# A change to a kernel

A Trainium2 kernel in raw Bass. Each change is traced through the code before it is run; then its result is given, and at the end why.

## The inputs

From the reference program:

~~~python
kernel_name = 'mk_prb_d1_jaxref_r4_01b6f6'
~~~

The reference program's inputs, by name, type and shape:

~~~text
L0_attn_X: float32 [8, 1024, 256]
L0_attn_W_Q: float32 [8, 256, 32]
L0_attn_W_K: float32 [8, 256, 32]
L0_attn_W_V: float32 [8, 256, 32]
L0_attn_W_G: float32 [256, 256]
L0_attn_W_O: float32 [256, 256]
L0_attn_gn_weight: float32 [256]
L0_attn_gn_bias: float32 [256]
L0_ffn_w_gate: float32 [704, 256]
L0_ffn_w_up: float32 [704, 256]
L0_ffn_w_down: float32 [256, 704]
~~~

## The kernel

This version passes the check below. Parts that the changes do not touch are left out, as marked.

~~~python
import math
from contextlib import ExitStack
import numpy as np
import concourse.bass as bass
from concourse import mybir
F32 = mybir.dt.float32
F16 = mybir.dt.float16
BF16 = mybir.dt.bfloat16
F32R = mybir.dt.float32r
ALU = mybir.AluOpType
ACT = mybir.ActivationFunctionType
AX_X = mybir.AxisListType.X
P = 128
B, S, D = 8, 1024, 256
H, HD = 8, 32
G = 2
HG = H // G
F = 704
FH = F // 2
CHUNKS = S // P
TILES = B * CHUNKS
KD = D // P
KF = -(-F // P)
FL = F - (KF - 1) * P
NW = 2 * F // P
BLOCK = 16
UNROLL = 4
EPS = 1e-5
SCALE_BASE = 128
GROW = 2.0**22 * 16 / 15
LEAST = 2.0**22 * (1 + 2.0**-7)
DOWN = 1 - 2.0**-23
def tables():
# ... lines 34 to 55 left out
    causal = np.tile((np.arange(P)[None, :] >= np.arange(P)[:, None])[:, None, :], (1, HG, 1))
    keep = np.tile(np.arange(TILES + 1)[None, :] % CHUNKS != 0, (P, 1))
    return dict(
        cos=cos, sin=sin, move=move.reshape(P, G * P), causal=causal.reshape(P, HG * P), keep=keep,
        ident=np.eye(P),
    )
def block_kernel(nc, x, w_q, w_k, w_v, w_g, w_o, gn_w, gn_b, w_gate, w_up, w_down, cos_d, sin_d,
# ... lines 63 to 65 left out
    with ExitStack() as ctx:
        def sb(name, shape, dt=F32):
            return ctx.enter_context(nc.sbuf_tensor(name, shape, dt))
        def sem(name):
            return ctx.enter_context(nc.semaphore(name))
        per_tile = {}
        def stage(name, ops=1):
            made = sem(name)
            per_tile[name] = ops
            return made
        def upto(name, n, ops=None):
            return n * per_tile[name] + (per_tile[name] if ops is None else ops)
        w_qkvg = sb("w_qkvg", [P, KD, 4 * D])
        w_out = sb("w_out", [P, KD, D])
        w_qkvg_hi = sb("w_qkvg_hi", [P, KD, 4 * D], F32R)
        w_qkvg_lo = sb("w_qkvg_lo", [P, KD, 4 * D], F32R)
        w_gu_hi = sb("w_gu_hi", [P, KD, 2 * F], F32R)
        w_gu_lo = sb("w_gu_lo", [P, KD, 2 * F], F32R)
        w_dn_hi = sb("w_dn_hi", [P, KF, D], F32R)
        w_dn_lo = sb("w_dn_lo", [P, KF, D], F32R)
        gnw = sb("gnw", [P, D])
        gnb = sb("gnb", [P, D])
# ... lines 88 to 92 left out
        ident = sb("ident", [P, P])
# ... lines 94 to 98 left out
        NBW = (NW * D + KD * F) // BLOCK
# ... lines 100 to 106 left out
        xn = sb("xn", [P, 2, D])
# ... lines 108 to 113 left out
        xq = sb("xq", [P, 2, D])
        xT = sb("xT", [P, 2 * KD, P])
        xT_hi = sb("xT_hi", [P, 2 * KD, P], F32R)
        xT_lo = sb("xT_lo", [P, 2 * KD, P], F32R)
# ... lines 118 to 120 left out
        val = sb("val", [P, 2, D])
        gate = sb("gate", [P, D])
        gate_w = sb("gate_w", [P, 2, D])
        gate_b = sb("gate_b", [P, 2, D])
        kT = sb("kT", [P, G, P])
        qT = sb("qT", [P, G, P])
        q_diag = sb("q_diag", [P, G, HG, P])
# ... lines 128 to 136 left out
        zT = sb("zT", [P, KD, P])
# ... lines 138 to 147 left out
        hT_hi = sb("hT_hi", [P, KF, P], F32R)
        hT_lo = sb("hT_lo", [P, KF, P], F32R)
        y_out = sb("y_out", [P, 2, D])
        bank = [ctx.enter_context(nc.psum_tensor(f"bank{i}", [P, 512], F32)) for i in range(8)]
        b_xT = b_zT = bank[0]
        b_qkT = b_kv = b_move = bank[1]
        b_qk = bank[2]
        b_s = [bank[2], bank[6]]
        b_vg = b_y = bank[3]
# ... lines 157 to 159 left out
        b_out = bank[7]
        w_landed = sem("w_landed")
        c_landed = sem("c_landed")
# ... lines 163 to 171 left out
        x_quant = stage("x_quant", 8)
# ... lines 173 to 176 left out
        centred = stage("centred", 3)
        normed = stage("normed", 5)
# ... lines 179 to 183 left out
        gates = stage("gates", 2)
        gn_rstd = stage("gn_rstd")
        h_divided = stage("h_divided")
        xT_low = stage("xT_low")
        hT_low = stage("hT_low", 2)
        v_copy = stage("v_copy")
        gate_silu = stage("gate_silu")
        silus = stage("silus", 2)
        qk_copy = stage("qk_copy", 2 + HG)
        z_copy = stage("z_copy")
        hT_copy = stage("hT_copy", 4)
        state_copy = stage("state_copy", HG)
        xT_copy = stage("xT_copy", 2)
# ... lines 197 to 199 left out
        x_turned = stage("x_turned")
        qk_ready = stage("qk_ready")
        vg_ready = stage("vg_ready")
        gu_ready = stage("gu_ready", 2)
# ... lines 204 to 206 left out
        s_ready = stage("s_ready", 2)
        kv_ready = stage("kv_ready")
        y_ready = stage("y_ready")
        moved = stage("moved")
        out_ready = stage("out_ready")
        def steps(eng, step):
            for i in range(-2, FIRST):
                step(i, i % UNROLL)
            steady = (TILES - 3 - FIRST) // UNROLL * UNROLL
            with eng.Fori(0, steady // UNROLL) as turn:
                for k in range(FIRST, FIRST + UNROLL):
                    step(turn * UNROLL + k, k % UNROLL, inside=True)
            for i in range(steady + FIRST, TILES + 1):
                step(i, i % UNROLL)
        def exists(n, inside):
            return inside or 0 <= n < TILES
        def blocks(ap):
            return ap.rearrange("p (b k) -> p b k", k=BLOCK)
        def heads(ap):
            return ap.rearrange("p (h d) -> p h d", d=HD)
        def pairs(ap):
            return ap.rearrange("p (n t) -> p n t", t=2)
        def spread(ap, k=BLOCK):
            return ap.unsqueeze(2).broadcast_to([P, ap.shape[1], k])
# ... lines 231 to 245 left out
        def _(sp):
            gate_tiles, rest = divmod(F, P)
            raw_gu = raw[:, 0:NW * D].rearrange("p (j d) -> p j d", d=D)
            sp.dma_start(raw_gu[:, 0:gate_tiles, :],
                         w_gate[0:gate_tiles * P, :].rearrange("(j p) d -> p j d", p=P)).then_inc(w_landed, 16)
            sp.dma_start(raw_gu[0:rest, gate_tiles, :], w_gate[gate_tiles * P:F, :]).then_inc(w_landed, 16)
            sp.dma_start(raw_gu[rest:P, gate_tiles, :], w_up[0:P - rest, :]).then_inc(w_landed, 16)
            sp.dma_start(raw_gu[:, gate_tiles + 1:NW, :],
                         w_up[P - rest:F, :].rearrange("(j p) d -> p j d", p=P)).then_inc(w_landed, 16)
            sp.dma_start(raw[:, NW * D:].rearrange("p (j f) -> p j f", f=F),
                         w_down.rearrange("(j p) f -> p j f", p=P)).then_inc(w_landed, 16)
            def load(n, slot, inside):
                if inside or n >= UNROLL:
                    sp.wait_ge(summed, upto("summed", n - UNROLL))
                if inside or n >= 1:
                    sp.wait_ge(loaded, upto("loaded", n - 1))
                sp.dma_start(x_in[:, slot, :], x_t[bass.ds(n * P, P), :]).then_inc(loaded, 16)
            def step(i, u, inside=False):
                if not inside and i == -2:
                    for n in range(3):
                        load(n, n, False)
                if exists(i - 1, inside):
                    sp.wait_ge(summed, upto("summed", i - 1))
                    if inside or i - 1 >= 1:
                        sp.wait_ge(stored, upto("stored", i - 2))
                    sp.dma_start(out_t[bass.ds((i - 1) * P, P), :], y_out[:, (u - 1) % 2, :]).then_inc(stored, 16)
                if inside or 0 <= i < TILES - 3:
                    load(i + 3, (u + 3) % UNROLL, inside)
            steps(sp, step)
            sp.wait_ge(stored, upto("stored", TILES - 1))
        @block.gpsimd
        def _(pool):
            pool.memset(q_diag[:], 0.0).then_inc(cleared, 1)
            pool.memset(state[:], 0.0).then_inc(cleared, 1)
            pool.memset(power[:], -0.5).then_inc(cleared, 1)
            pool.wait_ge(cleared, 3)
            def step(i, u, inside=False):
                if exists(i - 1, inside):
                    pool.wait_ge(h_quant, upto("h_quant", i - 1, 4))
                    pool.tensor_tensor(blocks(h_quot[:]), blocks(h[:, (u - 1) % 2, :]), spread(h_inv[:]),
                                       ALU.mult).then_inc(h_divided, 1)
                if exists(i, inside):
                    pool.wait_ge(rope, upto("rope", i))
                    if inside or i >= 2:
                        pool.wait_ge(kv_ready, upto("kv_ready", i - 2))
                    pool.tensor_tensor(qk[:, u % 2, :], qk_cos[:], qk_sin[:], ALU.add).then_inc(rope_add, 1)
                if exists(i - 1, inside):
                    pool.wait_ge(normed, upto("normed", i - 1, 2))
                    pool.tensor_tensor(y_rstd[:], y_var[:], power[:], ALU.pow).then_inc(gn_rstd, 1)
                if exists(i + 2, inside):
                    pool.wait_ge(norm, upto("norm", i + 2, 3))
                    pool.tensor_tensor(rstd[:], var_eps[:], power[:, 0:1], ALU.pow).then_inc(x_rstd, 1)
                if exists(i, inside):
                    pool.wait_ge(gate_silu, upto("gate_silu", i))
                    if not inside and i == 0:
                        pool.wait_ge(c_landed, 16 * CONSTS)
                    if inside or i >= 2:
                        pool.wait_ge(normed, upto("normed", i - 2))
                    pool.tensor_tensor(gate_w[:, u % 2, :], gate[:], gnw[:], ALU.mult).then_inc(gates, 1)
                    pool.tensor_tensor(gate_b[:, u % 2, :], gate[:], gnb[:], ALU.mult).then_inc(gates, 1)
                if exists(i + 2, inside):
                    pool.wait_ge(x_quant, upto("x_quant", i + 2, 4))
                    pool.tensor_tensor(blocks(x_quot[:]), blocks(xn[:, u % 2, :]), spread(x_inv[:]),
                                       ALU.mult).then_inc(x_divided, 1)
                if exists(i - 1, inside):
                    half = KF // 2
                    if inside or i >= 2:
                        pool.wait_ge(out_ready, upto("out_ready", i - 2))
                    for part in range(2):
                        ks = slice(part * half, (part + 1) * half)
                        pool.wait_ge(hT_copy, upto("hT_copy", i - 1, 2 * part + 2))
                        pool.tensor_tensor(hT_lo[:, ks, :], hT[:, ks, :], hT_hi[:, ks, :].bitcast(F32),
                                           ALU.subtract).then_inc(hT_low, 1)
                if exists(i + 1, inside):
                    pool.wait_ge(xT_copy, upto("xT_copy", i + 1))
                    if inside or i >= 0:
                        pool.wait_ge(gu_ready, upto("gu_ready", i))
                    pool.tensor_tensor(xT_lo[:], xT[:], xT_hi[:].bitcast(F32), ALU.subtract).then_inc(xT_low, 1)
            steps(pool, step)
        @block.vector
        def _(dve):
            dve.wait_ge(w_landed, 16 * 5)
            dve.tensor_reduce(w_inv[:], blocks(raw[:]), AX_X, ALU.max, apply_absolute_value=True).then_inc(w_ops, 1)
            dve.wait_ge(w_ops, 1)
            dve.tensor_scalar(w_scale[:], w_inv[:], 1.0 / 6.0, 1e-12, ALU.mult, ALU.max).then_inc(w_ops, 1)
            dve.wait_ge(w_ops, 2)
            dve.reciprocal(w_inv[:], w_scale[:]).then_inc(w_ops, 1)
            dve.wait_ge(w_ops, 3)
            dve.tensor_scalar(w_inv[:], w_inv[:], DOWN, None, ALU.mult).then_inc(w_ops, 1)
            dve.wait_ge(w_ops, 4)
            dve.tensor_tensor(blocks(w_quot[:]), blocks(raw[:]), spread(w_inv[:]), ALU.mult).then_inc(w_ops, 1)
            dve.wait_ge(w_abs, 1)
            dve.tensor_scalar(w_magic[:], w_magic[:], LEAST, None, ALU.max).then_inc(w_ops, 1)
            dve.wait_ge(w_ops, 6)
            dve.tensor_tensor(w_quot[:], w_quot[:], w_magic[:], ALU.add).then_inc(w_ops, 1)
            dve.wait_ge(w_ops, 7)
            dve.tensor_tensor(w_grid[:], w_quot[:], w_magic[:], ALU.subtract).then_inc(w_ops, 1)
            dve.wait_ge(w_ops, 8)
            dve.tensor_tensor(blocks(raw[:]), blocks(w_grid[:]), spread(w_scale[:]), ALU.mult).then_inc(w_ops, 1)
            dve.wait_ge(c_landed, 16 * CONSTS)
            dve.wait_ge(w_high, 1)
            dve.tensor_tensor(w_qkvg_lo[:], w_qkvg[:], w_qkvg_hi[:].bitcast(F32), ALU.subtract).then_inc(w_low, 1)
            for m, (hi, lo, src) in enumerate(weight_groups()):
                dve.wait_ge(w_high, m + 2)
                dve.tensor_tensor(lo, src, hi.bitcast(F32), ALU.subtract).then_inc(w_low, 1)
            def step(i, u, inside=False):
                here, last, ahead = exists(i, inside), exists(i - 1, inside), exists(i + 2, inside)
                v, w = (u - 1) % 2, (u + 2) % UNROLL
                hl = h[:, v, :]
                if last:
                    dve.wait_ge(y_ready, upto("y_ready", i - 1))
                    dve.tensor_reduce(y_mean[:], heads(b_y[:, 0:D]), AX_X, ALU.add).then_inc(centred, 1)
                    dve.wait_ge(h_mul, upto("h_mul", i - 1))
                    dve.tensor_reduce(h_max[:], blocks(hl), AX_X, ALU.max,
                                      apply_absolute_value=True).then_inc(h_quant, 1)
                    dve.wait_ge(centred, upto("centred", i - 1, 1))
                    dve.tensor_scalar(y_mean[:], y_mean[:], 1.0 / HD, None, ALU.mult).then_inc(centred, 1)
                    dve.wait_ge(h_quant, upto("h_quant", i - 1, 1))
                    dve.tensor_scalar(h_scale[:], h_max[:], 1.0 / 6.0, 1e-12, ALU.mult, ALU.max).then_inc(h_quant, 1)
                    dve.wait_ge(centred, upto("centred", i - 1, 2))
                    dve.tensor_tensor(heads(y_cent[:]), heads(b_y[:, 0:D]), spread(y_mean[:], HD),
                                      ALU.subtract).then_inc(centred, 1)
                    dve.wait_ge(h_quant, upto("h_quant", i - 1, 2))
                    dve.reciprocal(h_max[:], h_scale[:]).then_inc(h_quant, 1)
                if here:
                    dve.wait_ge(qk_ready, upto("qk_ready", i))
                    if not inside and i == 0:
                        dve.wait_ge(c_landed, 16 * CONSTS)
                    if inside or i >= 1:
                        dve.wait_ge(rope_add, upto("rope_add", i - 1))
                    dve.tensor_tensor(qk_cos[:], b_qk[:, :], cos[:], ALU.mult).then_inc(rope, 1)
                if last:
                    dve.wait_ge(h_quant, upto("h_quant", i - 1, 3))
                    if inside or i >= 2:
                        dve.wait_ge(h_divided, upto("h_divided", i - 2))
                    dve.tensor_scalar(h_inv[:], h_max[:], DOWN, None, ALU.mult).then_inc(h_quant, 1)
                if here:
                    dve.tensor_tensor(pairs(qk_sin[:]), pairs(b_qk[:, :])[:, :, ::-1], pairs(sin[:]),
                                      ALU.mult).then_inc(rope, 1)
                if ahead:
                    dve.wait_ge(loaded, upto("loaded", i + 2))
                    dve.bn_stats(stats[:], x_in[:, w, :]).then_inc(norm, 1)
                if last:
                    dve.wait_ge(squared, upto("squared", i - 1))
                    dve.tensor_reduce(y_var[:], heads(y_sq[:]), AX_X, ALU.add).then_inc(normed, 1)
                if ahead and last:
                    dve.wait_ge(norm, upto("norm", i + 2, 1))
                if last:
                    dve.wait_ge(normed, upto("normed", i - 1, 1))
                    dve.tensor_scalar(y_var[:], y_var[:], 1.0 / HD, EPS, ALU.mult, ALU.add).then_inc(normed, 1)
                if ahead:
                    if not last:
# ... lines 398 to 405 left out
                if here:
                    dve.wait_ge(silus, upto("silus", i, 1))
                    dve.tensor_tensor(h[:, u % 2, 0:FH], silu[:, 0, :], b_up[0][:, 0:FH], ALU.mult).then_inc(h_mul, 1)
                if last:
                    dve.wait_ge(h_quant, upto("h_quant", i - 1, 5))
                    dve.tensor_tensor(h_quot[:], h_quot[:], h_magic[:], ALU.add).then_inc(h_quant, 1)
                    dve.wait_ge(gn_rstd, upto("gn_rstd", i - 1))
                    dve.tensor_tensor(heads(y_cent[:]), heads(y_cent[:]), spread(y_rstd[:], HD),
                                      ALU.mult).then_inc(normed, 1)
                    dve.wait_ge(h_quant, upto("h_quant", i - 1, 6))
                    dve.tensor_tensor(h_grid[:], h_quot[:], h_magic[:], ALU.subtract).then_inc(h_quant, 1)
                    dve.wait_ge(normed, upto("normed", i - 1, 3))
                    dve.wait_ge(gates, upto("gates", i - 1))
                    dve.tensor_tensor(y_cent[:], y_cent[:], gate_w[:, v, :], ALU.mult).then_inc(normed, 1)
                    dve.wait_ge(h_quant, upto("h_quant", i - 1, 7))
                    if inside or i >= 2:
                        dve.wait_ge(h_turned, upto("h_turned", i - 2))
                    dve.tensor_tensor(blocks(hq[:]), blocks(h_grid[:]), spread(h_scale[:]),
                                      ALU.mult).then_inc(h_quant, 1)
                    dve.wait_ge(normed, upto("normed", i - 1, 4))
                    if inside or i >= 2:
                        dve.wait_ge(z_turned, upto("z_turned", i - 2))
                    dve.tensor_tensor(z[:], y_cent[:], gate_b[:, v, :], ALU.add).then_inc(normed, 1)
                if ahead:
                    dve.wait_ge(x_rstd, upto("x_rstd", i + 2))
                    if inside or i >= 0:
                        dve.wait_ge(x_turned, upto("x_turned", i))
                    dve.tensor_scalar(xn[:, w % 2, :], x_in[:, w, :], mean_var[:, 0:1], rstd[:],
                                      ALU.subtract, ALU.mult).then_inc(norm, 1)
                if here:
                    dve.wait_ge(silus, upto("silus", i, 2))
                    dve.tensor_tensor(h[:, u % 2, FH:F], silu[:, 1, :], b_up[1][:, 0:FH], ALU.mult).then_inc(h_mul, 1)
                if ahead:
                    dve.wait_ge(norm, upto("norm", i + 2))
                    dve.tensor_reduce(x_max[:], blocks(xn[:, w % 2, :]), AX_X, ALU.max,
                                      apply_absolute_value=True).then_inc(x_quant, 1)
                    dve.wait_ge(x_quant, upto("x_quant", i + 2, 1))
                    dve.tensor_scalar(x_scale[:], x_max[:], 1.0 / 6.0, 1e-12, ALU.mult, ALU.max).then_inc(x_quant, 1)
                    dve.wait_ge(x_quant, upto("x_quant", i + 2, 2))
                    dve.reciprocal(x_max[:], x_scale[:]).then_inc(x_quant, 1)
                    dve.wait_ge(x_quant, upto("x_quant", i + 2, 3))
                    dve.tensor_scalar(x_inv[:], x_max[:], DOWN, None, ALU.mult).then_inc(x_quant, 1)
                if here:
                    for g in range(G):
                        dve.wait_ge(s_ready, upto("s_ready", i, g + 1))
                        if g == 0 and (inside or i >= 1):
                            dve.wait_ge(y_ready, upto("y_ready", i - 1))
                        dve.tensor_tensor(probs[:, g, :], b_s[g][:, :], causal[:], ALU.mult).then_inc(masked, 1)
                if ahead:
                    dve.wait_ge(x_abs, upto("x_abs", i + 2))
                    dve.tensor_scalar(x_magic[:], x_magic[:], LEAST, None, ALU.max).then_inc(x_quant, 1)
                if here:
                    dve.wait_ge(kv_ready, upto("kv_ready", i))
                    if inside or i >= 1:
                        dve.wait_ge(state_copy, upto("state_copy", i - 1))
                        dve.wait_ge(moved, upto("moved", i - 1))
                    else:
                        dve.wait_ge(cleared, 3)
                    dve.tensor_tensor(state_kv[:], state[:], b_kv[:, 0:D], ALU.add).then_inc(kv_add, 1)
                if ahead:
                    dve.wait_ge(x_quant, upto("x_quant", i + 2, 5))
                    dve.tensor_tensor(x_quot[:], x_quot[:], x_magic[:], ALU.add).then_inc(x_quant, 1)
                if last:
                    dve.wait_ge(out_ready, upto("out_ready", i - 1))
                    if inside or i - 1 >= 2:
                        dve.wait_ge(stored, upto("stored", i - 3))
                    dve.tensor_tensor(y_out[:, v, :], b_out[:, 0:D], x_in[:, (u - 1) % UNROLL, :],
                                      ALU.add).then_inc(summed, 1)
                if ahead:
                    dve.wait_ge(x_quant, upto("x_quant", i + 2, 6))
                    dve.tensor_tensor(x_grid[:], x_quot[:], x_magic[:], ALU.subtract).then_inc(x_quant, 1)
                    dve.wait_ge(x_quant, upto("x_quant", i + 2, 7))
                    dve.tensor_tensor(blocks(xq[:, w % 2, :]), blocks(x_grid[:]), spread(x_scale[:]),
                                      ALU.mult).then_inc(x_quant, 1)
            steps(dve, step)
        @block.scalar
        def _(act):
            n = 0
            for c, src in enumerate((w_q, w_k, w_v)):
                for k in range(KD):
                    act.dma_start(
                        w_qkvg[:, k, c * D:(c + 1) * D].rearrange("p (h d) -> p h d", d=HD),
                        src[:, k * P:(k + 1) * P, :].rearrange("h p d -> p h d")).then_inc(c_landed, 16)
                    n += 1
            for dst, src in (
                (w_qkvg[:, :, 3 * D:4 * D], w_g.rearrange("(k p) d -> p k d", p=P)),
                (w_out[:], w_o.rearrange("(k p) d -> p k d", p=P)),
                (gnw[:], gn_w.rearrange("(a d) -> a d", a=1).broadcast_to([P, D])),
                (gnb[:], gn_b.rearrange("(a d) -> a d", a=1).broadcast_to([P, D])),
                (cos[:], cos_d), (sin[:], sin_d), (move[:], move_d.rearrange("p (g c) -> p g c", g=G)),
                (causal[:], causal_d), (keep[:], keep_d), (ident[:], ident_d),
            ):
                act.dma_start(dst, src).then_inc(c_landed, 16)
                n += 1
            assert n == CONSTS
            act.wait_ge(w_ops, 5)
            act.activation(w_magic[:], w_quot[:], ACT.Abs, scale=GROW).then_inc(w_abs, 1)
            act.wait_ge(c_landed, 16 * CONSTS)
            act.activation(w_qkvg_hi[:], w_qkvg[:], ACT.Copy).then_inc(w_high, 1)
            for m, (hi, lo, src) in enumerate(weight_groups()):
                act.wait_ge(w_turned, m + 1)
                act.activation(hi, src, ACT.Copy).then_inc(w_high, 1)
            def step(i, u, inside=False):
                here, last, ahead = exists(i, inside), exists(i - 1, inside), exists(i + 2, inside)
                if last:
                    act.wait_ge(centred, upto("centred", i - 1))
                    act.activation(y_sq[:], y_cent[:], ACT.Square).then_inc(squared, 1)
                if here:
                    act.wait_ge(vg_ready, upto("vg_ready", i))
                    if inside or i >= 2:
                        act.wait_ge(y_ready, upto("y_ready", i - 2))
                    act.activation(val[:, u % 2, :], b_vg[:, 0:D], ACT.Copy).then_inc(v_copy, 1)
                    if inside or i >= 1:
                        act.wait_ge(gates, upto("gates", i - 1))
                    act.activation(gate[:], b_vg[:, D:2 * D], ACT.Silu).then_inc(gate_silu, 1)
                if last:
                    act.wait_ge(h_divided, upto("h_divided", i - 1))
                    if inside or i >= 2:
                        act.wait_ge(h_quant, upto("h_quant", i - 2, 7))
                    act.activation(h_magic[:], h_quot[:], ACT.Abs, scale=GROW).then_inc(h_abs, 1)
                if here:
                    for k in range(2):
                        act.wait_ge(gu_ready, upto("gu_ready", i, k + 1))
                        if inside or i >= 1:
                            act.wait_ge(h_mul, upto("h_mul", i - 1, k + 1))
                        act.activation(silu[:, k, :], b_gate[k][:, 0:FH], ACT.Silu).then_inc(silus, 1)
                    act.wait_ge(qk_turned, upto("qk_turned", i))
                    if inside or i >= 1:
                        act.wait_ge(y_ready, upto("y_ready", i - 1))
                    else:
                        act.wait_ge(cleared, 3)
                    turned = b_qkT[:, :].rearrange("p (w g c) -> p w g c", w=2, g=G)
                    act.activation(kT[:], turned[:, 1], ACT.Copy).then_inc(qk_copy, 1)
                    for r in range(HG):
                        rows = slice(r * HD, (r + 1) * HD)
                        act.activation(q_diag[rows, :, r, :], turned[rows, 0], ACT.Copy).then_inc(qk_copy, 1)
                    act.activation(qT[:], turned[:, 0], ACT.Copy).then_inc(qk_copy, 1)
                if last:
                    half = KF // 2
                    if inside or i >= 2:
                        act.wait_ge(out_ready, upto("out_ready", i - 2))
                        act.wait_ge(hT_low, upto("hT_low", i - 2))
                    for part in range(2):
                        ks = slice(part * half, (part + 1) * half)
                        src = b_hT[part][:, 0:half * P].rearrange("p (k c) -> p k c", k=half)
                        act.wait_ge(h_turned, upto("h_turned", i - 1, part + 1))
                        act.activation(hT_hi[:, ks, :], src, ACT.Copy).then_inc(hT_copy, 1)
                        act.activation(hT[:, ks, :], src, ACT.Copy).then_inc(hT_copy, 1)
                    act.wait_ge(z_turned, upto("z_turned", i - 1))
                    act.activation(zT[:], b_zT[:, 0:D].rearrange("p (k c) -> p k c", k=KD), ACT.Copy).then_inc(z_copy, 1)
                if ahead:
                    act.wait_ge(x_divided, upto("x_divided", i + 2))
                    act.activation(x_magic[:], x_quot[:], ACT.Abs, scale=GROW).then_inc(x_abs, 1)
                if exists(i + 1, inside):
                    act.wait_ge(x_turned, upto("x_turned", i + 1))
                    if inside or i >= 0:
                        act.wait_ge(gu_ready, upto("gu_ready", i))
                        act.wait_ge(xT_low, upto("xT_low", i))
                    src = b_xT[:, :].rearrange("p (k c) -> p k c", k=2 * KD)
                    act.activation(xT_hi[:], src, ACT.Copy).then_inc(xT_copy, 1)
                    act.activation(xT[:], src, ACT.Copy).then_inc(xT_copy, 1)
                if here:
                    act.wait_ge(moved, upto("moved", i))
                    for r in range(HG):
                        rows = slice(r * HD, (r + 1) * HD)
                        at = lambda t: t[:, 0:D].rearrange("p (g c) -> p g c", g=G)[rows, :, rows]
                        act.activation(at(state), at(b_move), ACT.Copy,
                                       scale=keep[rows, bass.ds(i + 1, 1)]).then_inc(state_copy, 1)
            steps(act, step)
        @block.tensor
        def _(pe):
            pe.wait_ge(c_landed, 16 * CONSTS)
            pe.wait_ge(w_ops, W_STEPS)
            m = 0
            def group(sources):
                nonlocal m
                if m >= 8:
                    pe.wait_ge(w_low, m - 6)
                for j, src in enumerate(sources):
                    ins = pe.transpose(bank[m % 8][0:src.shape[1], j * P:(j + 1) * P], src, ident[:])
                ins.then_inc(w_turned, 1)
                m += 1
            for k in range(KD):
# ... lines 589 to 594 left out
            pe.wait_ge(w_low, 1 + W_GROUPS)
            def product(out, hi, lo, w_hi, w_lo, k, start=False, stop=False):
                pe.matmul(out, hi[:, k], w_hi[:, k], start=start, stop=False)
                pe.matmul(out, hi[:, k], w_lo[:, k], start=False, stop=False)
                return pe.matmul(out, lo[:, k], w_hi[:, k], start=False, stop=stop)
            def step(i, u, inside=False):
                here, last = exists(i, inside), exists(i - 1, inside)
                if here:
                    pe.wait_ge(xT_copy, upto("xT_copy", i))
                    if inside or i >= 1:
                        pe.wait_ge(masked, upto("masked", i - 1, 1))
                    pe.wait_ge(xT_low, upto("xT_low", i))
                    for k in range(KD):
                        ins = product(b_qk[:, :], xT_hi, xT_lo, w_qkvg_hi[:, :, 0:2 * D], w_qkvg_lo[:, :, 0:2 * D],
                                      k, start=k == 0, stop=k == KD - 1)
                    ins.then_inc(qk_ready, 1)
                    if last:
                        pe.wait_ge(centred, upto("centred", i - 1))
                    for k in range(KD):
                        ins = product(b_vg[:, :], xT_hi, xT_lo, w_qkvg_hi[:, :, 2 * D:], w_qkvg_lo[:, :, 2 * D:],
                                      k, start=k == 0, stop=k == KD - 1)
                    ins.then_inc(vg_ready, 1)
                    for half in range(2):
                        if half == 0 and (inside or i >= 2):
                            pe.wait_ge(hT_copy, upto("hT_copy", i - 2))
                        if half == 1 and last:
                            pe.wait_ge(masked, upto("masked", i - 1, 2))
                        if half == 1 and (inside or i >= 2):
                            pe.wait_ge(summed, upto("summed", i - 2))
                        for dst, c in ((b_gate[half], half * FH), (b_up[half], F + half * FH)):
                            for k in range(KD):
                                ins = product(dst[:, 0:FH], xT_hi[:, KD:], xT_lo[:, KD:], w_gu_hi[:, :, c:c + FH],
                                              w_gu_lo[:, :, c:c + FH], k, start=k == 0, stop=k == KD - 1)
                        ins.then_inc(gu_ready, 1)
                    pe.wait_ge(rope_add, upto("rope_add", i))
                    if inside or i >= 1:
                        pe.wait_ge(state_copy, upto("state_copy", i - 1))
                    for k in range(2 * G):
                        ins = pe.transpose(b_qkT[:, k * P:(k + 1) * P], qk[:, u % 2, k * P:(k + 1) * P], ident[:])
                    ins.then_inc(qk_turned, 1)
                if last:
                    pe.wait_ge(h_quant, upto("h_quant", i - 1))
                    for part in range(2):
                        if here and part == 0:
                            pe.wait_ge(silus, upto("silus", i, 1))
                        if here and part == 1:
                            pe.wait_ge(h_mul, upto("h_mul", i, 1))
                        for j in range(KF // 2):
                            at = min((part * (KF // 2) + j) * P, F - P)
                            ins = pe.transpose(b_hT[part][:, j * P:(j + 1) * P], hq[:, at:at + P], ident[:])
                        ins.then_inc(h_turned, 1)
                if here:
                    pe.wait_ge(qk_copy, upto("qk_copy", i))
                    for g in range(G):
                        if g == 1:
                            pe.wait_ge(silus, upto("silus", i, 2))
                        pe.matmul(b_s[g][:, :], kT[:, g, :], q_diag[:, g].rearrange("p h c -> p (h c)"),
                                  start=True, stop=True).then_inc(s_ready, 1)
                if last:
                    pe.wait_ge(normed, upto("normed", i - 1))
                    if here:
                        pe.wait_ge(xT_copy, upto("xT_copy", i))
                    for k in range(KD):
                        ins = pe.transpose(b_zT[:, k * P:(k + 1) * P], z[:, k * P:(k + 1) * P], ident[:])
                    ins.then_inc(z_turned, 1)
                if here:
                    pe.wait_ge(v_copy, upto("v_copy", i))
                    for g in range(G):
                        cols = slice(g * P, (g + 1) * P)
                        ins = pe.matmul(b_kv[:, cols], qk[:, u % 2, D + g * P:D + (g + 1) * P],
                                        val[:, u % 2, cols], start=True, stop=True)
                    ins.then_inc(kv_ready, 1)
                if exists(i + 1, inside):
                    pe.wait_ge(x_quant, upto("x_quant", i + 1))
                    if last:
                        pe.wait_ge(z_copy, upto("z_copy", i - 1))
                    for j in range(2 * KD):
                        src = (xn if j < KD else xq)[:, (u + 1) % 2, (j % KD) * P:(j % KD + 1) * P]
                        ins = pe.transpose(b_xT[:, j * P:(j + 1) * P], src, ident[:])
                    ins.then_inc(x_turned, 1)
                if last:
                    pe.wait_ge(z_copy, upto("z_copy", i - 1))
                    if here:
                        pe.wait_ge(h_mul, upto("h_mul", i))
                    for k in range(KD):
                        pe.matmul(b_out[:, 0:D], zT[:, k, :], w_out[:, k, :], start=k == 0, stop=False)
                    pe.wait_ge(hT_copy, upto("hT_copy", i - 1))
                    pe.wait_ge(hT_low, upto("hT_low", i - 1))
                    for k in range(KF):
                        lo = P - FL if k == KF - 1 else 0
                        ins = product(b_out[:, 0:D], hT_hi[lo:P], hT_lo[lo:P], w_dn_hi[lo:P], w_dn_lo[lo:P],
                                      k, stop=k == KF - 1)
                    ins.then_inc(out_ready, 1)
                if here:
                    pe.wait_ge(masked, upto("masked", i))
                    pe.wait_ge(gate_silu, upto("gate_silu", i))
                    if inside or i >= 1:
                        pe.wait_ge(state_copy, upto("state_copy", i - 1))
                    for g in range(G):
                        cols = slice(g * P, (g + 1) * P)
                        pe.matmul(b_y[:, cols], qT[:, g, :], state[:, cols], start=True, stop=False)
                        for r in range(HG):
                            cols = slice((g * HG + r) * HD, (g * HG + r + 1) * HD)
                            ins = pe.matmul(b_y[:, cols], probs[:, g, r * P:(r + 1) * P], val[:, u % 2, cols],
                                            start=False, stop=r == HG - 1)
                    ins.then_inc(y_ready, 1)
                    pe.wait_ge(kv_add, upto("kv_add", i))
                    for g in range(G):
                        cols = slice(g * P, (g + 1) * P)
                        ins = pe.matmul(b_move[:, cols], move[:, g, :], state_kv[:, cols], start=True, stop=True)
                    ins.then_inc(moved, 1)
            steps(pe, step)
FIRST = 3
CONSTS = 3 * KD + 10
W_STEPS = 9
W_GROUPS = KD * (-(-2 * F // 512)) + 2 * KD
_INS = ["L0_attn_X", "L0_attn_W_Q", "L0_attn_W_K", "L0_attn_W_V", "L0_attn_W_G", "L0_attn_W_O",
        "L0_attn_gn_weight", "L0_attn_gn_bias", "L0_ffn_w_gate", "L0_ffn_w_up", "L0_ffn_w_down"]
def kernel(**inputs):
# ... lines 714 to 716 left out
    from concourse.bass_utils import run_bass_kernel_spmd as _run
    nc = _bacc.Bacc("TRN2", target_bir_lowering=False, num_devices=1)
    arrays, args = {}, []
    for name in _INS:
# ... lines 721 to 723 left out
    for name, a in arrays.items():
        args.append(nc.dram_tensor(name, a.shape, _mybir.dt.from_np(a.dtype), kind="ExternalInput").ap())
    args.append(nc.dram_tensor("out_0_dram", (B, S, D), _mybir.dt.float32, kind="ExternalOutput").ap())
# ... lines 727 to 730 left out
~~~

## The check

Each version is built for the chip and then run in the instruction-level simulator with its race detector on. The run must end, and the outputs must be finite and agree with the reference within bounds. A version can fail by a data race, a semaphore race, a deadlock, NaN or inf, wrong values, a read of memory that it has not written, or a refusal by the build. The simulator fills memory that was never written with NaN and refuses most reads of bytes that still belong to an earlier tile.

## Change 1, to the kernel above

~~~diff
--- before.py
+++ after.py
@@ -295,18 +295,15 @@
                 if exists(i + 2, inside):
                     pool.wait_ge(norm, upto("norm", i + 2, 3))
                     pool.tensor_tensor(rstd[:], var_eps[:], power[:, 0:1], ALU.pow).then_inc(x_rstd, 1)
-                if exists(i, inside):
-                    pool.wait_ge(gate_silu, upto("gate_silu", i))
-                    if not inside and i == 0:
-                        pool.wait_ge(c_landed, 16 * CONSTS)
-                    if inside or i >= 2:
-                        pool.wait_ge(normed, upto("normed", i - 2))
-                    pool.tensor_tensor(gate_w[:, u % 2, :], gate[:], gnw[:], ALU.mult).then_inc(gates, 1)
-                    pool.tensor_tensor(gate_b[:, u % 2, :], gate[:], gnb[:], ALU.mult).then_inc(gates, 1)
                 if exists(i + 2, inside):
                     pool.wait_ge(x_quant, upto("x_quant", i + 2, 4))
                     pool.tensor_tensor(blocks(x_quot[:]), blocks(xn[:, u % 2, :]), spread(x_inv[:]),
                                        ALU.mult).then_inc(x_divided, 1)
+                if exists(i + 1, inside):
+                    pool.wait_ge(xT_copy, upto("xT_copy", i + 1))
+                    if inside or i >= 0:
+                        pool.wait_ge(vg_ready, upto("vg_ready", i))
+                    pool.tensor_tensor(xT_lo[:], xT[:], xT_hi[:].bitcast(F32), ALU.subtract).then_inc(xT_low, 1)
                 if exists(i - 1, inside):
                     half = KF // 2
                     if inside or i >= 2:
@@ -316,11 +313,14 @@
                         pool.wait_ge(hT_copy, upto("hT_copy", i - 1, 2 * part + 2))
                         pool.tensor_tensor(hT_lo[:, ks, :], hT[:, ks, :], hT_hi[:, ks, :].bitcast(F32),
                                            ALU.subtract).then_inc(hT_low, 1)
-                if exists(i + 1, inside):
-                    pool.wait_ge(xT_copy, upto("xT_copy", i + 1))
-                    if inside or i >= 0:
-                        pool.wait_ge(gu_ready, upto("gu_ready", i))
-                    pool.tensor_tensor(xT_lo[:], xT[:], xT_hi[:].bitcast(F32), ALU.subtract).then_inc(xT_low, 1)
+                if exists(i, inside):
+                    pool.wait_ge(gate_silu, upto("gate_silu", i))
+                    if not inside and i == 0:
+                        pool.wait_ge(c_landed, 16 * CONSTS)
+                    if inside or i >= 2:
+                        pool.wait_ge(normed, upto("normed", i - 2))
+                    pool.tensor_tensor(gate_w[:, u % 2, :], gate[:], gnw[:], ALU.mult).then_inc(gates, 1)
+                    pool.tensor_tensor(gate_b[:, u % 2, :], gate[:], gnb[:], ALU.mult).then_inc(gates, 1)
             steps(pool, step)
         @block.vector
         def _(dve):
@@ -510,14 +510,6 @@
                 if last:
                     act.wait_ge(centred, upto("centred", i - 1))
                     act.activation(y_sq[:], y_cent[:], ACT.Square).then_inc(squared, 1)
-                if here:
-                    act.wait_ge(vg_ready, upto("vg_ready", i))
-                    if inside or i >= 2:
-                        act.wait_ge(y_ready, upto("y_ready", i - 2))
-                    act.activation(val[:, u % 2, :], b_vg[:, 0:D], ACT.Copy).then_inc(v_copy, 1)
-                    if inside or i >= 1:
-                        act.wait_ge(gates, upto("gates", i - 1))
-                    act.activation(gate[:], b_vg[:, D:2 * D], ACT.Silu).then_inc(gate_silu, 1)
                 if last:
                     act.wait_ge(h_divided, upto("h_divided", i - 1))
                     if inside or i >= 2:
@@ -539,7 +531,23 @@
                     for r in range(HG):
                         rows = slice(r * HD, (r + 1) * HD)
                         act.activation(q_diag[rows, :, r, :], turned[rows, 0], ACT.Copy).then_inc(qk_copy, 1)
+                if here:
+                    act.wait_ge(vg_ready, upto("vg_ready", i))
+                    if inside or i >= 2:
+                        act.wait_ge(y_ready, upto("y_ready", i - 2))
+                    act.activation(val[:, u % 2, :], b_vg[:, 0:D], ACT.Copy).then_inc(v_copy, 1)
+                    if inside or i >= 1:
+                        act.wait_ge(gates, upto("gates", i - 1))
+                    act.activation(gate[:], b_vg[:, D:2 * D], ACT.Silu).then_inc(gate_silu, 1)
                     act.activation(qT[:], turned[:, 0], ACT.Copy).then_inc(qk_copy, 1)
+                if exists(i + 1, inside):
+                    act.wait_ge(x_turned, upto("x_turned", i + 1))
+                    if inside or i >= 0:
+                        act.wait_ge(vg_ready, upto("vg_ready", i))
+                        act.wait_ge(xT_low, upto("xT_low", i))
+                    src = b_xT[:, :].rearrange("p (k c) -> p k c", k=2 * KD)
+                    act.activation(xT_hi[:], src, ACT.Copy).then_inc(xT_copy, 1)
+                    act.activation(xT[:], src, ACT.Copy).then_inc(xT_copy, 1)
                 if last:
                     half = KF // 2
                     if inside or i >= 2:
@@ -556,14 +564,6 @@
                 if ahead:
                     act.wait_ge(x_divided, upto("x_divided", i + 2))
                     act.activation(x_magic[:], x_quot[:], ACT.Abs, scale=GROW).then_inc(x_abs, 1)
-                if exists(i + 1, inside):
-                    act.wait_ge(x_turned, upto("x_turned", i + 1))
-                    if inside or i >= 0:
-                        act.wait_ge(gu_ready, upto("gu_ready", i))
-                        act.wait_ge(xT_low, upto("xT_low", i))
-                    src = b_xT[:, :].rearrange("p (k c) -> p k c", k=2 * KD)
-                    act.activation(xT_hi[:], src, ACT.Copy).then_inc(xT_copy, 1)
-                    act.activation(xT[:], src, ACT.Copy).then_inc(xT_copy, 1)
                 if here:
                     act.wait_ge(moved, upto("moved", i))
                     for r in range(HG):
@@ -608,12 +608,6 @@
                         ins = product(b_qk[:, :], xT_hi, xT_lo, w_qkvg_hi[:, :, 0:2 * D], w_qkvg_lo[:, :, 0:2 * D],
                                       k, start=k == 0, stop=k == KD - 1)
                     ins.then_inc(qk_ready, 1)
-                    if last:
-                        pe.wait_ge(centred, upto("centred", i - 1))
-                    for k in range(KD):
-                        ins = product(b_vg[:, :], xT_hi, xT_lo, w_qkvg_hi[:, :, 2 * D:], w_qkvg_lo[:, :, 2 * D:],
-                                      k, start=k == 0, stop=k == KD - 1)
-                    ins.then_inc(vg_ready, 1)
                     for half in range(2):
                         if half == 0 and (inside or i >= 2):
                             pe.wait_ge(hT_copy, upto("hT_copy", i - 2))
@@ -632,6 +626,27 @@
                     for k in range(2 * G):
                         ins = pe.transpose(b_qkT[:, k * P:(k + 1) * P], qk[:, u % 2, k * P:(k + 1) * P], ident[:])
                     ins.then_inc(qk_turned, 1)
+                    if last:
+                        pe.wait_ge(centred, upto("centred", i - 1))
+                    for k in range(KD):
+                        ins = product(b_vg[:, :], xT_hi, xT_lo, w_qkvg_hi[:, :, 2 * D:], w_qkvg_lo[:, :, 2 * D:],
+                                      k, start=k == 0, stop=k == KD - 1)
+                    ins.then_inc(vg_ready, 1)
+                if exists(i + 1, inside):
+                    pe.wait_ge(x_quant, upto("x_quant", i + 1))
+                    if inside or i >= 2:
+                        pe.wait_ge(z_copy, upto("z_copy", i - 2))
+                    for j in range(2 * KD):
+                        src = (xn if j < KD else xq)[:, (u + 1) % 2, (j % KD) * P:(j % KD + 1) * P]
+                        ins = pe.transpose(b_xT[:, j * P:(j + 1) * P], src, ident[:])
+                    ins.then_inc(x_turned, 1)
+                if here:
+                    pe.wait_ge(qk_copy, upto("qk_copy", i, 1 + HG))
+                    for g in range(G):
+                        if g == 1:
+                            pe.wait_ge(silus, upto("silus", i, 2))
+                        pe.matmul(b_s[g][:, :], kT[:, g, :], q_diag[:, g].rearrange("p h c -> p (h c)"),
+                                  start=True, stop=True).then_inc(s_ready, 1)
                 if last:
                     pe.wait_ge(h_quant, upto("h_quant", i - 1))
                     for part in range(2):
@@ -643,47 +658,36 @@
                             at = min((part * (KF // 2) + j) * P, F - P)
                             ins = pe.transpose(b_hT[part][:, j * P:(j + 1) * P], hq[:, at:at + P], ident[:])
                         ins.then_inc(h_turned, 1)
-                if here:
-                    pe.wait_ge(qk_copy, upto("qk_copy", i))
-                    for g in range(G):
-                        if g == 1:
-                            pe.wait_ge(silus, upto("silus", i, 2))
-                        pe.matmul(b_s[g][:, :], kT[:, g, :], q_diag[:, g].rearrange("p h c -> p (h c)"),
-                                  start=True, stop=True).then_inc(s_ready, 1)
                 if last:
                     pe.wait_ge(normed, upto("normed", i - 1))
-                    if here:
-                        pe.wait_ge(xT_copy, upto("xT_copy", i))
+                    if exists(i + 1, inside):
+                        pe.wait_ge(xT_copy, upto("xT_copy", i + 1))
                     for k in range(KD):
                         ins = pe.transpose(b_zT[:, k * P:(k + 1) * P], z[:, k * P:(k + 1) * P], ident[:])
                     ins.then_inc(z_turned, 1)
                 if here:
                     pe.wait_ge(v_copy, upto("v_copy", i))
+                    pe.wait_ge(qk_copy, upto("qk_copy", i))
                     for g in range(G):
                         cols = slice(g * P, (g + 1) * P)
                         ins = pe.matmul(b_kv[:, cols], qk[:, u % 2, D + g * P:D + (g + 1) * P],
                                         val[:, u % 2, cols], start=True, stop=True)
                     ins.then_inc(kv_ready, 1)
-                if exists(i + 1, inside):
-                    pe.wait_ge(x_quant, upto("x_quant", i + 1))
-                    if last:
-                        pe.wait_ge(z_copy, upto("z_copy", i - 1))
-                    for j in range(2 * KD):
-                        src = (xn if j < KD else xq)[:, (u + 1) % 2, (j % KD) * P:(j % KD + 1) * P]
-                        ins = pe.transpose(b_xT[:, j * P:(j + 1) * P], src, ident[:])
-                    ins.then_inc(x_turned, 1)
-                if last:
-                    pe.wait_ge(z_copy, upto("z_copy", i - 1))
+                if last:
                     if here:
                         pe.wait_ge(h_mul, upto("h_mul", i))
+                    pe.wait_ge(hT_copy, upto("hT_copy", i - 1))
+                    lows = [slice(0, P)] * (KF - 1) + [slice(P - FL, P)]
+                    for k, rows in enumerate(lows):
+                        pe.matmul(b_out[:, 0:D], hT_hi[rows, k], w_dn_hi[rows, k], start=k == 0, stop=False)
+                        pe.matmul(b_out[:, 0:D], hT_hi[rows, k], w_dn_lo[rows, k], start=False, stop=False)
+                    pe.wait_ge(z_copy, upto("z_copy", i - 1))
                     for k in range(KD):
-                        pe.matmul(b_out[:, 0:D], zT[:, k, :], w_out[:, k, :], start=k == 0, stop=False)
-                    pe.wait_ge(hT_copy, upto("hT_copy", i - 1))
-                    pe.wait_ge(hT_low, upto("hT_low", i - 1))
-                    for k in range(KF):
-                        lo = P - FL if k == KF - 1 else 0
-                        ins = product(b_out[:, 0:D], hT_hi[lo:P], hT_lo[lo:P], w_dn_hi[lo:P], w_dn_lo[lo:P],
-                                      k, stop=k == KF - 1)
+                        pe.matmul(b_out[:, 0:D], zT[:, k, :], w_out[:, k, :], start=False, stop=False)
+                    for k, rows in enumerate(lows):
+                        if k % (KF // 2) == 0:
+                            pe.wait_ge(hT_low, upto("hT_low", i - 1, k // (KF // 2) + 1))
+                        ins = pe.matmul(b_out[:, 0:D], hT_lo[rows, k], w_dn_hi[rows, k], start=False, stop=k == KF - 1)
                     ins.then_inc(out_ready, 1)
                 if here:
                     pe.wait_ge(masked, upto("masked", i))
~~~

### Trace

1. The diff, hunk by hunk.
 - Pool: the gates block (`gate_w`, `gate_b`, sem `gates`) moves to the end of the step. The `xT_lo` block moves ahead of `hT_lo`, and its `gu_ready(i)` wait becomes `vg_ready(i)`.
 - Act: `val`/`gate` (bank 3) move between the `q_diag` copies and `qT`. The `xT_hi`/`xT` copies (bank 0) move ahead of the hT/zT copies and wait on `vg_ready(i)`.
 - PE: the vg product (bank 3) moves after the qk transposes. The x transposes (bank 0) move up and wait `z_copy(i-2)`. The score matmuls (banks 2, 6) go before the hT transposes and wait `qk_copy` at `1 + HG`. The z transposes wait `xT_copy(i+1)`. `b_kv` gains the full `qk_copy(i)` wait. The `b_out` sum (bank 7) is reordered into hi products, then zT, then lo products.

2. Pool `xT_lo`. Who reads xT_hi and xT_lo of tile i last? The order on PE is now qk, gate/up, vg, and vg ends with `ins.then_inc(vg_ready, 1)`. The Trainium skill's TensorE page says that matmuls start and complete in program order, so vg_ready(i) covers all three readers. Both rewriters wait for it: Pool with `pool.wait_ge(vg_ready, upto("vg_ready", i))` and Act with the same line. Act also waits `xT_low(i)`, so Pool has finished reading the old xT and xT_hi. At i=-1 there is no prior reader, and the guard `i >= 0` skips the wait. Closed.

3. Pool gates at the end of the step. Is gate overwritten too early, or gate_w too early? Act waits `gates(i-1)`, count 2(i-1)+2, before the Silu into gate. Pool waits `normed(i-2)` in full before it rewrites slot i%2. DVE waits `gates(i-1)` in step i before reading the slot. The `c_landed` wait for gnw/gnb travels with the block at i=0. Closed.

4. Act val/gate and bank 3. Banks: `b_vg = b_y = bank[3]`. vg(i) overwrites y(i-1), whose readers are the two DVE operations behind `centred`; PE waits centred(i-1), count 3(i-1)+3, when `last`. vg(i-1) was read by v_copy and gate_silu(i-1), and PE waited for both in step i-1 before kv and y. y(i) is still written after `v_copy(i)` and `gate_silu(i)`. val slot i%2 waits y_ready(i-2), which follows kv(i-2) on PE. Closed.

5. Split `qk_copy`. The stage has 2+HG = 6 operations: kT, four q_diag rows, qT. `upto("qk_copy", i, 1 + HG)` is 6i+5, and the fifth increment is the last q_diag row, since qT remains last. The scores need kT and q_diag only. qT is read by y, after the wait for 6i+6 added before kv. That wait also protects bank 1: kv overwrites `turned`, which the qT copy reads. The qT write for tile i follows Act's own wait y_ready(i-1), made before kT. Closed.

6. Bank 0, shared by b_xT and b_zT, has the riskiest ordering.
 - x(i+1) is written in step i. The last contents are z(i-2), written in PE step i-1 and read under z_copy(i-2); the new wait is exactly that. x(i) was read under xT_copy(i), waited for at the top of step i.
 - z(i-1) is then written after `xT_copy(i+1)`. For i=3: x(4) waits z_copy(1), count 2; z(2) waits xT_copy(4), count 10. These match one z_copy and two xT_copy operations per tile.
 - i=1: no z exists before x(2). i=-1 and i=0: no earlier z, and step 0 waits xT_copy(0).
 - i=63: exists(64) is false; no new x is written, and x(63) was waited for at the top. z(61) was waited for in step 62 before `b_out`. i=64: z(62) was read before `b_out` of step 63.
 Closed.

7. Source slots. x transposes of tile i+1 read xn/xq slot (i+1)%2 after x_quant(i+1), complete at the end of DVE step i-1. DVE rewrites that slot in step i+1, for tile i+3, after `x_turned(i+1)`. Closed.

8. Scores before hT. Bank 2: scores g=0 replace b_qk, whose DVE readers end with rope; PE waits rope_add(i), and Pool waited for the whole rope stage. Bank 6: scores g=1 keep `silus(i,2)`. The b_gate, b_up and b_hT lines are left out, but the waits on the hT transposes (`silus(i,1)`, `h_mul(i,1)`) stay with them, and the gate/up waits `hT_copy(i-2)`, `masked(i-1,2)` and `summed(i-2)` are untouched. At i=1, step 0 had no hT, but masked(0,1) follows both h_mul(0) operations on the in-order DVE queue. Closed.

9. The `b_out` group. KF=6, FL=704-640=64, so `lows` is five full slices and 64:128. The first hi product has `start=k == 0`; as the Trainium skill's PSUM page says of first_mm, it clears the bits of the bank on the written quadrants. All outputs span 128 partitions and the same 256 columns. zT now has start=False and adds. Every lo product adds, and only k=5 stops. The terms are the same: hi·hi, hi·lo and lo·hi for six k, plus two zT products. `hT_hi[rows, k]` is the same view as `hT_hi[lo:P][:, k]`. hT_lo parts: k=0 waits hT_low part 1 (tiles 0–2), k=3 waits part 2. The bank's previous reader summed(i-2) is waited for in gate/up; at i=64, h_quant(63) follows summed(62) on DVE. h_mul(i) stays. zT rewriting on Act still waits out_ready(i-2), as do hT_hi and Pool's hT_lo. Closed.

10. Deadlock, middle step i. Does any engine wait for something behind itself?
 - PE: qk needs xT_low(i) (Pool step i-1). Gate/up needs step i-1 results. The transposes need rope_add(i): DVE rope, then Pool's second block. vg needs centred(i-1), early in DVE. x(i+1) needs x_quant(i+1), DVE step i-1.
 - Act: silus need gu_ready; kT needs qk_turned; val needs vg_ready; gate needs gates(i-1), the end of Pool step i-1; xT needs x_turned(i+1), which PE issues before the scores. All precede anything PE asks of Act next.
 - DVE: up to `x_inv` it needs silus(i), gates(i-1) and Pool's gn_rstd and x_rstd, which lie before Pool's xT_lo. masked(i) needs the scores. x_abs(i+2) needs Act past hT and zT: PE hT needs h_quant(i-1) and h_mul(i,1), earlier on DVE; z needs normed(i-1), also earlier, and xT_copy(i+1), earlier on Act.
 - Pool: x_quot(i+2) needs x_quant 4, before masked. xT_lo needs xT_copy(i+1); hT_lo needs h_turned via Act; gates need gate_silu(i), earlier on Act. The end of Pool step i-1 needs only step i-1 work.
 - PE `b_out` needs hT_low(i-1); DVE then meets kv_ready(i) and out_ready(i-1) in PE's order.
 No cycle. DVE lines 398–405 are left out; they are unchanged, and the surrounding waits place them.

11. First and last trips. At i=-1, Act waits x_turned(0) before x_magic(1); PE step -1 needs x_quant(0), finished in DVE step -2 with Act's step -2 x_abs. At i=64 only `last` blocks run, and their waits name tile 63. The loop covers i=3..58 with `inside`, so i+2 is at most 60 and every tile exists. Each semaphore keeps one incrementing engine and the same count per tile, so no wait can be met by another engine's increment.

12. No fault was found. The riskiest new access is the early x(i+1) transpose into bank 0, closed by `pe.wait_ge(z_copy, upto("z_copy", i - 2))` together with `pe.wait_ge(xT_copy, upto("xT_copy", i + 1))` before z. Sums change only in order. The forecast is a pass.

Verdict before the run: it passes the check (chance of passing: 92 in 100).

### Result

The version passed the check.

## Why change 1 passed

A near version failed with a data race:

~~~text
PsumBankConflict: PSUM bank conflict (core 0): PE WRITE(bank1) and the earlier Activation READ(bank1) both use PSUM bank 1, partitions 0-31, and nothing orders them: the earlier instruction is Activation instruction #42 and engine PE is only synchronized with Activation instructions through #40.
Prior Instruction I-2003 : ACT Activation out=[dt.float32@qT_set:[[256, 128], [1, 256]]] in=[dt.float32@bank1_set:[[512, 128], [1, 256]], 0, 1, 0] func=ActivationFunctionType.Copy  update:S[qk_copy]++1
[cut]
~~~

From that version to this one:

~~~diff
--- before.py
+++ after.py
@@ -668,4 +668,5 @@
                 if here:
                     pe.wait_ge(v_copy, upto("v_copy", i))
+                    pe.wait_ge(qk_copy, upto("qk_copy", i))
                     for g in range(G):
                         cols = slice(g * P, (g + 1) * P)
@@ -674,14 +675,14 @@
                     ins.then_inc(kv_ready, 1)
                 if last:
-                    pe.wait_ge(z_copy, upto("z_copy", i - 1))
                     if here:
                         pe.wait_ge(h_mul, upto("h_mul", i))
-                    for k in range(KD):
-                        pe.matmul(b_out[:, 0:D], zT[:, k, :], w_out[:, k, :], start=k == 0, stop=False)
                     pe.wait_ge(hT_copy, upto("hT_copy", i - 1))
                     lows = [slice(0, P)] * (KF - 1) + [slice(P - FL, P)]
                     for k, rows in enumerate(lows):
-                        pe.matmul(b_out[:, 0:D], hT_hi[rows, k], w_dn_hi[rows, k], start=False, stop=False)
+                        pe.matmul(b_out[:, 0:D], hT_hi[rows, k], w_dn_hi[rows, k], start=k == 0, stop=False)
                         pe.matmul(b_out[:, 0:D], hT_hi[rows, k], w_dn_lo[rows, k], start=False, stop=False)
+                    pe.wait_ge(z_copy, upto("z_copy", i - 1))
+                    for k in range(KD):
+                        pe.matmul(b_out[:, 0:D], zT[:, k, :], w_out[:, k, :], start=False, stop=False)
                     for k, rows in enumerate(lows):
                         if k % (KF // 2) == 0:
@@ -690,5 +691,4 @@
                     ins.then_inc(out_ready, 1)
                 if here:
-                    pe.wait_ge(qk_copy, upto("qk_copy", i))
                     pe.wait_ge(masked, upto("masked", i))
                     pe.wait_ge(gate_silu, upto("gate_silu", i))
~~~

The easiest place to break is bank 1, since `b_qkT = b_kv = b_move = bank[1]`. In this version the scores wait for `qk_copy` only at `1 + HG`, that is 6i+5, so they no longer prove that the sixth copy, `qT`, has read the bank. `b_kv` then overwrites it. `pe.wait_ge(v_copy, upto("v_copy", i))` does not help, because Act now issues `val` and `gate` before `qT`.

The line that keeps it right is `pe.wait_ge(qk_copy, upto("qk_copy", i))` before the `b_kv` matmuls. The near version had that wait only after them, before `masked`. Its message names the `qT` copy, Act #42, as the earlier read of bank 1, with PE synchronized through #40. Two places before `qT` on Act stands `val`, whose semaphore is `v_copy`, so the PE write is likely the first `b_kv` matmul.

In the kernel before the change the scores waited for all six copies, which covered `b_kv` too. The deciding rule comes from the message, and the Trainium skill's PSUM page agrees: accesses by two engines to one bank and quadrant need a semaphore between them.

Bank 0 holds by `z_copy(i-2)` before the early transposes and `xT_copy(i+1)` before z.

On a chip. No chip run of this version is shown, and a pass in the simulator leaves that open.

The trace in hindsight. The forecast was right. Step 5 decided it: it counts 6i+5 against 6i+6 and says the wait before kv "also protects bank 1", which is the near version's race. Step 12 put the greatest risk in bank 0 instead; that access is closed by the lines it quotes.

Two steps hold a false statement. Step 11: "At i=64 only `last` blocks run, and their waits name tile 63". Several name tile 62, such as `out_ready` at i-2 and `h_divided` at i-2, and `stored` at i-3 names 61; none is unreachable. Step 6 says that z(61) was waited for, and z(62) read, before `b_out` of steps 62 and 63. In this version the `z_copy` wait at i-1 stands inside that group, after the hi products, which is still before the next write to bank 0.

Steps 8 and 10 rested partly on left-out lines: the banks of `b_gate`, `b_up` and `b_hT`, and part of DVE's order. The pass settles those doubts for the simulator only.

To carry over. When a wait on a multi-step semaphore is lowered to a partial count, list every later write to the bank that the remaining steps still read, and check that the full count, or the increment of a later compute instruction on the same in-order engine, is awaited before the first such write.
